# A change to a kernel

A Trainium2 kernel in raw Bass for eight cores. Each change is traced through the code before it is run; then its result is given, and at the end why.

## The inputs

From the reference program:

~~~python
kernel_name = 'mk_macaron_d2_jaxref_r8_4c7148'
~~~

The reference program's inputs, by name, type and shape, before any split over the cores:

~~~text
L0_attn_x_bld: float32 [8, 512, 128]
L0_attn_Wq: float32 [128, 16, 64]
L0_attn_Wkv_down: float32 [128, 32]
L0_attn_Wk_up: float32 [32, 16, 64]
L0_attn_Wv_up: float32 [32, 16, 64]
L0_attn_Wout: float32 [16, 64, 128]
L0_ffn_W1: float32 [128, 512]
L0_ffn_b1: float32 [512]
L0_ffn_W2: float32 [512, 128]
L0_ffn_b2: float32 [128]
L1_attn_W_attn: float32 [128, 384]
L1_attn_W_proj: float32 [128, 128]
L1_ffn_w_gate: float32 [352, 128]
L1_ffn_w_up: float32 [352, 128]
L1_ffn_w_down: float32 [128, 352]
~~~

## The kernel

This version passes the check below. Parts that the changes do not touch are left out, as marked.

~~~python
from contextlib import ExitStack
import numpy as np
import concourse.bass as bass
from concourse import mybir
F32 = mybir.dt.float32
F32R = mybir.dt.float32r
BF16 = mybir.dt.bfloat16
U32 = mybir.dt.uint32
ALU = mybir.AluOpType
ACT = mybir.ActivationFunctionType
AX = mybir.AxisListType.X
P = 128
CORES = 8
B, L, D = 1, 512, 128
T = L // P
INTER = 512
C1 = INTER // P
H = 16
G = 4
NG = H // G
LD, HD = 32, 64
HD2 = 8
# ... lines 23 to 27 left out
NEG = -1e30
ROWS = 96
UNITS = 10
PCOL = (0, 512, 1024, 896)
# ... lines 32 to 35 left out
NAT_PIECES = (((0, 3, 0),), ((0, 0, 0), (0, 2, 128)), ((1, 3, 0),), ((1, 0, 0), (1, 2, 128)),
              ((0, 1, 0), (1, 1, 256)))
MAIN_PIECES = (((0, 0, 0),), ((1, 0, 0),), ((0, 1, 0), (0, 3, 384)), ((1, 1, 0), (1, 3, 384)),
# ... lines 39 to 48 left out
        self.scale, self.inv, self.mg = scale, inv, mg
class LayerSems:
    def __init__(self, sem, i):
# ... lines 52 to 58 left out
        self.res = sem(f"l{i}_res")
# ... lines 60 to 66 left out
class AttentionSems(LayerSems):
    def __init__(self, sem, i):
        LayerSems.__init__(self, sem, i)
        self.q = sem(f"l{i}_q")
        self.qh = sem(f"l{i}_qh")
        self.ql = sem(f"l{i}_ql")
        self.nat = sem(f"l{i}_nat")
        self.mx = sem(f"l{i}_mx")
        self.ml = sem(f"l{i}_ml")
        self.mt = sem(f"l{i}_mt")
        self.mr = sem(f"l{i}_mr")
        self.main = sem(f"l{i}_main")
        self.ex = sem(f"l{i}_ex")
# ... lines 80 to 88 left out
        self.kh = sem(f"l{i}_kh")
        self.kl = sem(f"l{i}_kl")
        self.pk = sem(f"l{i}_pk")
        self.vp = sem(f"l{i}_vp")
        self.qst = [sem(f"l{i}_qst{j}") for j in range(2)] if i == 1 else None
# ... lines 94 to 106 stand in the diff
class Fp4Sems(LayerSems):
    def __init__(self, sem, i):
        LayerSems.__init__(self, sem, i)
# ... lines 110 to 135 left out
def wait(eng, sem, count):
    if count > 0:
        eng.wait_ge(sem, count)
# ... lines 139 to 141 left out
    for _ in range(times):
# ... lines 143 to 149 left out
        last = dve.bn_stats(k.stats[:, t, :], k.x[:, t, :])
# ... lines 151 to 156 left out
        last = dve.bn_aggr(k.mv[:, t, :], k.stats[:, t, :])
# ... lines 158 to 168 left out
        last = dve.tensor_scalar(k.nrm[:, t, :], k.x[:, t, :], k.mv[:, t, 0:1],
                                 k.rstd[:, t:t + 1], ALU.subtract, ALU.mult)
# ... lines 171 to 178 left out
        last = pe.transpose(bank[:, n * P:(n + 1) * P], src[:, t, :], k.ident[:, :])
    last.then_inc(s.tr, 1)
def turned(act, k, s, a, bank):
    act.wait_ge(s.tr, a + 1)
    act.activation(k.nT[:, cols_of(a)], bank[:, 0:HT * P], ACT.Copy).then_inc(s.nT, 1)
# ... lines 184 to 190 left out
        last = pe.matmul(out, k.w1[:, c * P:(c + 1) * P], k.nT[:, cols_of(a)],
                         start=True, stop=True)
# ... lines 193 to 208 left out
def mlp_bias(pool, k, s, a):
    pool.wait_ge(s.n, a + 1)
    pool.tensor_tensor(k.x[:, half_of(a), :], k.x[:, half_of(a), :],
                       k.b2[:, :].unsqueeze(1).to_broadcast([P, HT, D]), ALU.add).then_inc(s.xb, 1)
def mlp_residual(dve, k, s, a):
    dve.wait_ge(s.y, a + 1)
    dve.wait_ge(s.xb, a + 1)
    xs = k.x[:, half_of(a), :].rearrange("p t d -> p (t d)")
    dve.scalar_tensor_tensor(xs, k.bank[5 + 2 * a][:, 0:HT * P], 0.5, xs, ALU.mult, ALU.add)\
# ... lines 218 to 224 stand in the diff
    pair, u = divmod(n - PAIR_UNITS - 1, PAIR_UNITS)
    return pair if u == 0 and 0 <= pair < 2 * NG else None
def project_at(n):
    g, u = divmod(n - 4, UNITS)
    return g + 2 if u == 0 and 0 <= g < NG - 2 else None
def group_done(n, latent, after):
    g, u = divmod(n - main_lag(latent) - (UNITS - 1) - after, UNITS)
    return g if u == 0 and 0 <= g < NG else None
def steps(latent):
    return range(ALL_UNITS + main_lag(latent))
class Spare:
    def __init__(self, k):
        self.k, self.next = k, 0
    def take(self):
        i = self.next
# ... lines 240 to 254 stand in the diff
    lag = main_lag(latent)
    spare = Spare(k)
    free = [[], []]
    def take(*readers):
        i = spare.next
        for sem, count in free[i]:
            wait(pe, sem, count)
        free[i] = readers
        return spare.take()
# ... lines 264 to 275 stand in the diff
            if latent:
                pe.wait_ge(s.qst[g % 2], 48 * (g // 2 + 1))
                if g == 0:
                    pe.wait_ge(s.kl, 1)
# ... lines 280 to 287 stand in the diff
            j = 2 * (u // 5) + h
# ... lines 289 to 295 stand in the diff
            where, what = out[:, first:first + P], mask[:, :]
        else:
            step = diagonals[1] - first
            where = out[:, :].rearrange("p (n c) -> p n c", c=P)[:, first // P::step // P, :]
            what = mask[:, :].unsqueeze(1).to_broadcast([P, 2, P])
        return pe.matmul(where, k.ident_b[:, :], what, start=False, stop=True)
    def maxima(pair):
        out = take((s.ml, pair + 1))
        g, h = divmod(2 * pair, G)
# ... lines 305 to 338 stand in the diff
            for h in range(G):
                c = PCOL[j] + (t - j) * P
                last = row_sum(g, h, t, k.probs[:, g % 2, h, c:c + P],
                               (j, t) == (KEY_ORDER[0], 0) and (latent or g % SET == 0),
                               (j, t) == (KEY_ORDER[-1], T - 1) and g % SET == SET - 1)
# ... lines 344 to 350 stand in the diff
        for t in range(1, T):
            for h in range(G):
                last = row_sum(g, h, t, k.psum[:, g % 2, h, (t - 1) * P:t * P], False,
                               (g, t) == (SET - 1, T - 1))
        if g < NG - 2:
            last.then_inc(s.den, 1)
    def values(g, j):
        if j == KEY_ORDER[0]:
            if g < NG - 1:
                wait(pe, s.yt, g)
            else:
                pe.wait_ge(s.mx, ALL_UNITS)
            if latent:
                pe.wait_ge(s.ln, 1)
            else:
                pe.wait_ge(s.v, 1)
# ... lines 367 to 373 stand in the diff
            else:
                c = (G * g + h) * HD2
                val, pr = k.v5[:, j, c:c + 32], k.pdec
            w = L - j * P if latent else min(L - j * P, (T - 1) * P)
            parts = ((0, w, j == KEY_ORDER[0]),)
            if not latent and j == KEY_ORDER[1]:
                parts = ((0, w - P, False), (w - P, w, False))
            for c0, c1, first in parts:
                last = pe.matmul(k.bank[VALUE_BANKS[g]][h * 32:(h + 1) * 32, j * P + c0:j * P + c1], val,
                                 pr[:, g % 2, h, PCOL[j] + c0:PCOL[j] + c1],
                                 start=first, stop=(j == KEY_ORDER[-1]))
        if j == KEY_ORDER[-1]:
            last.then_inc(s.pv, 1)
    def project(g):
        out = take((s.qh, g + 1), (s.ql, g + 1))
        pe.matmul(out[:, :], k.wqk[:, g, :, :].rearrange("p c j -> p (c j)"), k.nT[:, :],
                  start=True, stop=True).then_inc(s.q, 1)
    def project_all(w, done, hi, lo):
        out = take((hi, 1), (lo, 1))
        pe.matmul(out[:, :], w[:, :], k.nT[:, :], start=True, stop=True).then_inc(done, 1)
# ... lines 394 to 397 left out
    def all_values():
        out = take((s.ln if latent else s.v, 1))
        w = LD if latent else D
        for t in range(T):
# ... lines 402 to 410 left out
        project(1)
    else:
        project_all(k.wk5, s.pk, s.kh, s.kl)
        project_all(k.wq5, s.q, s.qh, s.ql)
    if not latent:
# ... lines 416 to 427 stand in the diff
        pair = maxima_at(n)
        if pair is not None:
            maxima(pair)
        for i, j in enumerate(KEY_ORDER):
            g = group_done(n, latent, VALUES_AFTER[not latent] + 2 * i)
# ... lines 433 to 437 left out
        for i, j in enumerate(KEY_ORDER):
# ... lines 439 to 441 left out
        if n == ALL_UNITS + lag - 2:
            sums(NG - 1, KEY_ORDER[0])
        if n == ALL_UNITS + lag - 1 and latent:
            sums_of_tiles(NG - 2)
        if n == ALL_UNITS + SPREAD_AFTER:
            pe.wait_ge(s.mx, ALL_UNITS)
            pe.wait_ge(s.ml, 2 * NG)
            for a in HALVES:
                att_spread(pe, k, s, 0, a)
        if n < lag:
            warm(pe, k, 3, WARM["natural"])
    if latent:
        values(NG - 1, KEY_ORDER[0])
    for j in KEY_ORDER[1:]:
        sums(NG - 1, j)
    if not latent:
        for g in range(NG - 1):
            for i, j in enumerate(KEY_ORDER):
                if UNITS * g + lag + UNITS - 1 + VALUES_AFTER[1] + 2 * i >= ALL_UNITS + lag:
                    values(g, j)
        values(NG - 1, KEY_ORDER[0])
    for j in KEY_ORDER[1:]:
        values(NG - 1, j)
SET = 2
SPREAD_BANKS = ((6, 7), (0, 4))
SPREAD_AFTER = 6
TINY = 1e-30
def groups_of(which):
    return range(SET * which, SET * (which + 1))
def att_spread(pe, k, s, which, a):
    pe.wait_ge(s.rd, which + 1)
    if which == 1:
        pe.wait_ge(s.yt, NG - 1)
    out = k.bank[SPREAD_BANKS[which][a]]
    for n, g in enumerate(groups_of(which)):
        for m, t in enumerate(tiles_of(a)):
# ... lines 478 to 490 left out
def att_tail_tensor(pe, k, s, latent, after_half):
    pe.wait_ge(s.ex, ALL_UNITS)
# ... lines 493 to 502 left out
def att_scalar(act, k, s, latent, after_values=None):
    lag = main_lag(latent)
    spare = Spare(k)
    def maxima(pair):
        bank = spare.take()
        act.wait_ge(s.mt, pair + 1)
        wait(act, s.mst[pair % 2], 32 * (pair // 2))
        act.activation(k.mrow[:, 0, pair % 2, :], bank[0:2 * T, 0:P], ACT.Copy).then_inc(s.mr, 1)
    def exps(n):
        g, u = divmod(n, UNITS)
        if u == 0:
            wait(act, s.den, g - 1)
            if latent:
                wait(act, s.ps, 3 * (g - 1))
                wait(act, s.pv, g - 1)
            else:
                wait(act, s.dc, g - 1)
                wait(act, s.dd, g - 1)
        act.wait_ge(s.main, n + 1)
        src = k.bank[2 + u % 2]
        h, j, _ = MAIN_PIECES[u % 5][0]
        head = 2 * (u // 5) + h
        if j == 2:
            act.activation(k.probs[:, g % 2, head:head + 2, PCOL[2]:],
                           src[:, :].rearrange("p (h c) -> p h c", h=2), ACT.Exp).then_inc(s.ex, 1)
        else:
            act.activation(k.probs[:, g % 2, head, PCOL[j]:PCOL[j] + 512], src[:, :], ACT.Exp)\
               .then_inc(s.ex, 1)
    def project(g):
        bank = spare.take()
        act.wait_ge(s.q, g + 1)
        wait(act, s.qst[g % 2], 48 * (g // 2))
        act.activation(k.qpair[:, 2 * (g % 2), :], bank[:, :], ACT.Copy).then_inc(s.qh, 1)
    def project_all(i, done, hi):
# ... lines 537 to 548 stand in the diff
        act.activation(k.kst[0:ROWS, 0, :], bank[0:ROWS, :], ACT.Copy).then_inc(s.kh, 1)
    def all_values():
        bank = spare.take()
        act.wait_ge(s.vp, 1)
        if latent:
            act.activation(k.latn[:, :, :].rearrange("p t c -> p (t c)"),
                           bank[:, 0:T * LD], ACT.Copy).then_inc(s.ln, 1)
        else:
            act.activation(k.v5[:, :, 0:D], bank[:, :].rearrange("p (t c) -> p t c", t=T),
                           ACT.Copy).then_inc(s.v, 1)
    def weighted(g):
        act.wait_ge(s.pv, g + 1)
        act.activation(k.yT[:, g, :], k.bank[VALUE_BANKS[g]][:, :], ACT.Copy).then_inc(s.yt, 1)
# ... lines 562 to 567 left out
    else:
        project_all(0, s.pk, s.kh)
        project_all(2, s.q, s.qh)
# ... lines 571 to 580 stand in the diff
            exps(n - lag)
        g = project_at(n) if latent else None
        if g is not None:
            project(g)
        pair = maxima_at(n)
        if pair is not None:
            maxima(pair)
        g = group_done(n, latent, VALUES_AFTER[not latent] + 2 * T)
# ... lines 589 to 594 left out
def att_vector(dve, k, s, latent):
    spare = Spare(k)
    def top(n):
        g, u = divmod(n, UNITS)
        dve.wait_ge(s.nat, n + 1)
        src = k.bank[u % 2]
        j = 2 * (u // 5)
        pieces = NAT_PIECES[u % 5]
        if len({i for _, i, _ in pieces}) == 1:
            w = (pieces[0][1] + 1) * P
            last = dve.tensor_reduce(
                k.nmax[:, g % 2, j + pieces[0][0]:j + pieces[-1][0] + 1, pieces[0][1]],
                src[:, 0:len(pieces) * w].rearrange("p (h c) -> p h c", c=w), AX, ALU.max, negate=True)
        else:
            for h, i, c in pieces:
                last = dve.tensor_reduce(k.nmax[:, g % 2, j + h, i:i + 1], src[:, c:c + (i + 1) * P],
                                         AX, ALU.max, negate=True)
        last.then_inc(s.mx, 1)
    def low_maxima(pair):
        bank = spare.take()
        dve.wait_ge(s.mr, pair + 1)
        wait(dve, s.mst[pair % 2], 32 * (pair // 2))
        dve.tensor_tensor(k.mrow[:, 1, pair % 2, :], bank[0:2 * T, 0:P],
                          k.mrow[:, 0, pair % 2, :].bitcast(F32), ALU.subtract).then_inc(s.ml, 1)
    def project(g):
        bank = spare.take()
        dve.wait_ge(s.qh, g + 1)
        wait(dve, s.qst[g % 2], 48 * (g // 2))
        c = 2 * (g % 2)
        dve.tensor_tensor(k.qpair[:, c + 1, :], bank[:, :], k.qpair[:, c, :].bitcast(F32),
                          ALU.subtract).then_inc(s.ql, 1)
    def project_all(i, hi, lo):
        bank = spare.take()
        dve.wait_ge(hi, 1)
        dve.tensor_tensor(k.split[:, i + 1, :], bank[:, :], k.split[:, i, :].bitcast(F32),
                          ALU.subtract).then_inc(lo, 1)
    def latent_rows():
        bank = spare.take()
        dve.wait_ge(s.kh, 1)
        lo = k.kst[64:96, 0, :]
        dve.tensor_tensor(lo, bank[64:96, :], lo.bitcast(F32), ALU.subtract).then_inc(s.kl, 1)
    def decays(pair):
        g, heads = pair // 2, DVE_DECAYS[pair // 2]
        own = [h for h in heads if h // 2 == pair % 2]
        if own:
            decay(dve, k, s, g, own, s.dd if own[-1] == heads[-1] else None, PARTS)
    lag = main_lag(latent)
    if latent:
        project(0)
        latent_rows()
        project(1)
    else:
        project_all(0, s.kh, s.kl)
        project_all(2, s.qh, s.ql)
    spare.take()
    for n in steps(latent):
        if n < ALL_UNITS:
            top(n)
        g = project_at(n - 1) if latent else None
        if g is not None:
            project(g)
        pair = maxima_at(n - 1)
        if pair is not None:
            low_maxima(pair)
        if not latent:
            pair, u = divmod(n - lag - PAIR_UNITS - DECAY_AFTER, PAIR_UNITS)
# ... lines 661 to 665 left out
        for pair in (2 * NG - 2, 2 * NG - 1):
            decays(pair)
INVERSE_AT = 38
def att_inverse(dve, k, s, latent, which):
    dve.wait_ge(s.den, SET if which == 0 else NG - 1 if latent else NG)
    if which == 0:
        dve.wait_ge(k.row_masks, 1)
# ... lines 673 to 680 left out
    dve.scalar_tensor_tensor(k.rparts[:, :], k.rhigh[:, :].bitcast(F32), k.minus_low[:, :],
                             k.rden[:, :], ALU.mult, ALU.add).then_inc(s.rd, 1)
def att_normalise(dve, k, s, which):
    dve.wait_ge(s.yt, SET * (which + 1))
    for a in HALVES:
        dve.wait_ge(s.bc, 2 * which + a + 1)
        y = k.yT[:, SET * which:SET * (which + 1), cols_of(a)]
        dve.tensor_tensor(y, y, k.bank[SPREAD_BANKS[which][a]][:, :].rearrange("p (g c) -> p g c", g=SET),
                          ALU.mult).then_inc(s.yn, 1)
def att_residual(dve, k, s, a):
    dve.wait_ge(s.out, a + 1)
    xs = k.x[:, half_of(a), :].rearrange("p t d -> p (t d)")
    dve.tensor_tensor(xs, k.bank[2 + a][:, 0:HT * P], xs, ALU.add).then_inc(s.res, 1)
def decay(eng, k, s, g, heads, done, pieces):
    wait(eng, s.pv, g - 1)
    for pair in sorted({h // 2 for h in heads}):
        for c0, c1 in pieces:
            eng.wait_ge(s.ex, UNITS * g + PAIR_UNITS * pair + PIECE_UNITS[c1])
            for h in heads:
                if h // 2 == pair:
                    last = eng.tensor_tensor(k.pdec[:, g % 2, h, c0:c1], k.probs[:, g % 2, h, c0:c1],
                                             k.decay[:, c0:c1], ALU.mult)
# ... lines 703 to 729 stand in the diff
        pool.wait_ge(s.ps, n + 1)
        pool.tensor_tensor(out[:, :, P:], out[:, :, P:], p[:, :, PCOL[2]:PCOL[2] + 2 * P], ALU.add)\
            .then_inc(s.ps, 1)
        pool.wait_ge(s.ps, n + 2)
# ... lines 734 to 747 stand in the diff
    def copies(g):
        c, heads = 2 * (g % 2), slice(G * g, G * g + G)
        def high(r):
            sp.wait_ge(s.qh, g + 1)
            sp.dma_start(k.stack[r:r + LD, heads, :].bitcast(F32), k.qpair[:, c, :].bitcast(F32))\
              .then_inc(s.qst[g % 2], 16)
        def low():
            sp.wait_ge(s.ql, g + 1)
            sp.dma_start(k.stack[LD:2 * LD, heads, :].bitcast(F32), k.qpair[:, c + 1, :].bitcast(F32))\
              .then_inc(s.qst[g % 2], 16)
        return high, low
    def rows(pair):
        heads = slice(2 * pair, 2 * pair + 2)
        att_sync_maxima(sp, k, s, pair, [k.stack[ROWS + r:ROWS + r + 1, heads, :] for r in range(2)])
    for g in range(2):
        high, low = copies(g)
# ... lines 764 to 767 left out
    rows(0)
    high2(0)
    high2(2 * LD)
    rows(1)
    low2()
    rows(2)
    high3(0)
    high3(2 * LD)
    rows(3)
    low3()
    for pair in range(4, 2 * NG):
        rows(pair)
def att_sync_maxima(sp, k, s, pair, rows):
    for r, ready in enumerate((s.mr, s.ml)):
        sp.wait_ge(ready, pair + 1)
        sp.dma_start(rows[r].bitcast(F32), k.mrow[:, r, pair % 2, :].bitcast(F32))\
# ... lines 784 to 803 stand in the diff
def unit_h(a):
    return 2 + a
UNIT_BLOCKS = (HT * D // BLK,) * 2 + (HT * FI // BLK,) * 2
# ... lines 807 to 823 left out
def fp4_gate_up(pe, k, s, a, before):
    pe.wait_ge(s.nT, a + 1)
    wait(pe, s.hm, HT * a)
    if a == 0:
        pe.wait_ge(before.res, 2)
# ... lines 829 to 833 left out
def fp4_turn_product(pe, k, s, a):
    ready = rounded(pe, s, unit_h(a))
    wait(pe, s.hT, HT * a)
# ... lines 837 to 851 left out
def fp4_gate(act, k, s, a):
    wait(act, s.hm, HT * a)
# ... lines 854 to 856 left out
def fp4_copy_product(act, k, s, a):
    wait(act, s.dn, a)
    for n in range(HT):
        bank = k.bank[4 + n]
        act.wait_ge(s.ht, HT * a + n + 1)
        act.activation(k.hqT[0:FR, n, FT - 1, :], bank[0:FR, (FT - 1) * P:FT * P], ACT.Copy)
        act.activation(k.hqT[:, n, 0:FT - 1, :].rearrange("p c t -> p (c t)"),
                       bank[:, 0:(FT - 1) * P], ACT.Copy).then_inc(s.hT, 1)
def fp4_quantise(dve, s, unit, ready, src, xn, q, out):
    nb = src.shape[1] // HT
    tiles = tuple(enumerate((slice(0, nb), slice(nb, 2 * nb))))
# ... lines 868 to 877 left out
    for h, i in tiles:
        dve.wait_ge(s.dq, n + (h + 3))
        dve.reciprocal(q.inv[:, i], q.scale[:, i]).then_inc(s.dq, 1)
# ... lines 881 to 917 left out
def fp4_residual(dve, k, s, a):
    dve.wait_ge(s.dn, a + 1)
    xs = k.x[:, half_of(a), :].rearrange("p t d -> p (t d)")
    dve.scalar_tensor_tensor(xs, k.bank[7 - a][:, 0:HT * P], 0.5, xs, ALU.mult, ALU.add)\
       .then_inc(s.res, 1)
# ... lines 923 to 937 left out
def build(nc, a):
    ctx = ExitStack()
    with ctx:
        k = Buffers()
        def sb(name, shape, dt=F32):
            return ctx.enter_context(nc.sbuf_tensor(name, shape, dt))
        def sem(name):
            return ctx.enter_context(nc.semaphore(name))
        k.bank = [ctx.enter_context(nc.psum_tensor(f"bank{i}", [P, 512], F32)) for i in range(8)]
        k.x = sb("x", [P, T, D])
        k.ident = sb("ident", [P, P])
        k.ident_b = sb("ident_b", [P, P], BF16)
        k.mask_q = sb("mask_q", [P, P], BF16)
# ... lines 951 to 957 stand in the diff
        k.b2 = sb("b2", [P, D])
        k.wkv = sb("wkv", [P, 3, LD])
        k.wqk = sb("wqk", [P, NG, LD, G])
        k.wvo = sb("wvo", [P, NG, D])
        k.dsel = sb("dsel", [P, T * NG, LD])
        k.bsel = sb("bsel", [P, T * NG, P], F32R)
        k.wq5 = sb("wq5", [P, P])
# ... lines 965 to 971 stand in the diff
        k.stats = sb("stats", [P, T, 6])
        k.mv = sb("mv", [P, T, 2])
        k.ve = sb("ve", [P, T])
# ... lines 975 to 981 stand in the diff
        k.latn = sb("latn", [P, T, LD])
        k.v5 = sb("v5", [P, T, D + 32 - HD2])
# ... lines 984 to 992 stand in the diff
        k.rparts = sb("rparts", [P, P], F32R)
        k.minus_low = sb("minus_low", [P, 1])
        low = sb("low", [P, G, T * NG])
        k.gate_act = sb("gate_act", [P, 2])
        k.probs = sb("probs", [P, 2, G, PW])
        k.arena = sb("arena", [P, 2 * G * PW])
        k.pdec = k.arena[:, :].rearrange("p (a h c) -> p a h c", a=2, h=G)
        k.psum = k.arena[:, 2048:2048 + 2 * G * 3 * P].rearrange("p (a h c) -> p a h c", a=2, h=G)
# ... lines 1001 to 1017 left out
        def quant_buffers(n):
            nb = n // BLK
            return Quant(scale=cut(nb), inv=cut(nb), mg=cut(n).rearrange("p (n c) -> p n c", c=BLK))
# ... lines 1021 to 1023 left out
        flat = k.probs[:, :, :, :].rearrange("p a h c -> p (a h c)")
        cut = cutter(flat)
        wout = cut(H // 2, D)
        wqT, wkT, wvT = cut(H // 2, P), cut(H // 2, LD), cut(H // 2, LD)
        bsel_raw = cut(T * NG, P)
# ... lines 1029 to 1032 left out
        v, w_n = (w.rearrange("p (n c) -> p n c", c=BLK) for w in (w4, wn))
        on_blocks = [P, WCOLS // BLK, BLK]
        kinds = (MlpSems, AttentionSems, MlpSems, Fp4Sems, AttentionSems, Fp4Sems)
        S = [kinds[i](sem, i) for i in range(len(kinds))]
# ... lines 1037 to 1044 stand in the diff
        k.loaded, k.row_masks, k.ld_rest, k.act_w = (ld_x0, ld_x1), row_masks, ld_rest, act_w
        block = ctx.enter_context(nc.Block())
        x_dram = a["L0_attn_x_bld"].rearrange("b (t p) d -> p (b t) d", p=P)
        out_dram = a["out"].rearrange("b (t p) d -> p (b t) d", p=P)
        def load(eng, dst, src, done):
            eng.dma_start(dst, src).then_inc(done, 16)
        @block.sync
        def _(sp):
            load(sp, k.x[:, half_of(0), :], x_dram[:, half_of(0), :], ld_x0)
            load(sp, k.x[:, half_of(1), :], x_dram[:, half_of(1), :], ld_x1)
            load(sp, k.w1[:, :], a["L0_ffn_W1"], ld_mlp)
            sp.dma_start(k.b1[:, :], a["L0_ffn_b1"].rearrange("(c p) -> p c", p=P),
                         allow_slow_non_contiguous=True).then_inc(ld_mlp, 16)
            load(sp, k.w2[:, :, :], a["L0_ffn_W2"].rearrange("(c p) n -> p c n", p=P), ld_mlp)
            load(sp, k.b2[:, :], a["L0_ffn_b2"].rearrange("(o n) -> o n", o=1).to_broadcast([P, D]),
                 ld_mlp)
            for i in range(3):
                load(sp, k.wkv[:, i, :], a["L0_attn_Wkv_down"], ld_rest)
            sp.wait_ge(zeroed, 1)
            gate = w4[:, 0:FT * P].rearrange("p (c n) -> p c n", c=FT)
            up = w4[:, FT * P:2 * FT * P].rearrange("p (c n) -> p c n", c=FT)
            for w, n in ((gate, "L1_ffn_w_gate"), (up, "L1_ffn_w_up")):
                load(sp, w[:, 0:FT - 1, :], a[n][0:(FT - 1) * P, :].rearrange("(c p) n -> p c n", p=P),
                     ld_w4)
                load(sp, w[0:FR, FT - 1, :], a[n][(FT - 1) * P:FI, :], ld_w4)
            load(sp, w4[:, 2 * FT * P:], a["L1_ffn_w_down"], ld_w4)
            load(sp, wattn[:, :], a["L1_attn_W_attn"], ld_l4)
            load(sp, k.wv5[:, :], a["L1_attn_W_attn"][:, 2 * D:], ld_l4)
            load(sp, k.decay[:, :], a["decay"], ld_l4)
            sp.wait_ge(zeroed, 2)
            for h in range(H):
# ... lines 1076 to 1086 stand in the diff
                sp.dma_start(out_dram[:, half_of(h), :], k.x[:, half_of(h), :]).then_inc(stored, 16)
            sp.wait_ge(stored, 32)
        @block.gpsimd
        def _(pool):
            pool.memset(k.half_neg[:, :], -0.5)
            pool.memset(k.ident[:, :], 0.0).then_inc(by_pool, 1)
            pool.wait_ge(by_pool, 1)
            pool.affine_select(out=k.ident[:, :], in_=k.ident[:, :], compare_op=ALU.not_equal, fill=1.0,
                               base=0, pattern=[[-1, P]], channel_multiplier=1).then_inc(made, 1)
            pool.memset(w4, 0.0).then_inc(zeroed, 1)
# ... lines 1097 to 1099 left out
            pool.tensor_scalar(k.b2[:, :], k.b2[:, :], 0.5, 1.0, ALU.mult, ALU.mult)\
                .then_inc(by_pool, 1)
            pool.wait_ge(by_pool, 2)
            for h in HALVES:
                mlp_bias(pool, k, S[0], h)
            pool.memset(k.wp5[:, :, :], 0.0).then_inc(zeroed, 1)
            pool.memset(k.ident_b[:, :], 0.0)
            pool.memset(k.mask_q[:, :], 0.0)
            pool.memset(k.mask_k[:, :], 0.0)
# ... lines 1109 to 1115 stand in the diff
                pool.affine_select(out=k.ident_b[:, :], in_=k.ident_b[:, :], compare_op=ALU.not_equal,
                                   fill=1.0, base=0, pattern=[[-1, P]], channel_multiplier=1)\
                    .then_inc(picked, 1)
                pool.affine_select(out=k.mask_q[:, :], in_=k.mask_q[:, :], compare_op=ALU.is_ge,
                                   fill=NEG, base=0, pattern=[[-1, P]], channel_multiplier=1)\
                    .then_inc(picked, 1)
                pool.affine_select(out=k.mask_k[:, :], in_=k.mask_k[:, :], compare_op=ALU.is_ge,
                                   fill=NEG, base=0, pattern=[[1, P]], channel_multiplier=-1)\
                    .then_inc(picked, 1)
                pool.affine_select(out=low[:, :, :], in_=low[:, :, :], compare_op=ALU.not_equal, fill=-1.0,
                                   base=-T * NG, pattern=[[-32, G], [-1, T * NG]], channel_multiplier=1)\
                    .then_inc(picked, 1)
                ln_rstd(pool, k, S[1], 0)
                for part in range(2):
                    own = k.dsel[:, :, part * T * NG:(part + 1) * T * NG]
                    pool.affine_select(out=own, in_=own, compare_op=ALU.not_equal, fill=1.0, base=0,
                                       pattern=[[1, T * NG], [-1, T * NG]], channel_multiplier=0)\
                        .then_inc(picked, 1)
                ln_rstd(pool, k, S[1], 1)
                sel = bsel_raw[:, :, :].rearrange("p g (h c) -> p g h c", h=G)
                for part in range(2):
                    if part == 1:
                        pool.wait_ge(picked, 7)
                    pool.affine_select(out=sel, in_=sel, compare_op=ALU.not_equal, fill=1.0,
                                       base=-T * NG * part,
                                       pattern=[[-1, T * NG], [-32, G], [0, LD]], channel_multiplier=1)\
# ... lines 1142 to 1162 stand in the diff
            pool.tensor_tensor(wn, wn, wmg, ALU.subtract).then_inc(w4q, 1)
            pool.wait_ge(w4q, 2)
            pool.tensor_tensor(v, w_n, wscale.unsqueeze(2).to_broadcast(on_blocks), ALU.mult)\
# ... lines 1166 to 1184 left out
        def _(act):
# ... lines 1186 to 1191 left out
            act.wait_ge(made, 1)
# ... lines 1193 to 1208 left out
            act.activation(k.wvo[:, :, :].rearrange("p g d -> p (g d)"), k.bank[0][:, :], ACT.Copy)\
               .then_inc(act_w, 1)
            def selector():
                act.wait_ge(picked, 8)
                act.activation(k.bsel[:, :, :], bsel_raw[:, :, :], ACT.Copy)
            att_scalar(act, k, S[1], True, selector)
            act.wait_ge(ld_l4, 16 * (3 + H))
# ... lines 1216 to 1218 left out
            act.wait_ge(w4t, 1)
            for i in range(2):
                act.activation(k.wgu[:, i, :], k.bank[i][:, 0:FI], ACT.Copy)
# ... lines 1222 to 1227 stand in the diff
                                      wattn[:, c + LD:c + D].rearrange("p (g r) -> p g r", g=NG - 1),
                                      ACT.Copy, scale=scale)
            last.then_inc(act_w, 1)
# ... lines 1231 to 1236 left out
            act.activation(k.gate_act[:, 0:1], k.half_neg[:, 0:1], ACT.Silu)
            gated(S[3])
            act.activation(k.gate_act[:, 0:1], k.half_neg[:, 0:1], ACT.Exp)
            att_scalar(act, k, S[4], False)
            act.activation(k.gate_act[:, 0:1], k.half_neg[:, 0:1], ACT.Silu)
            gated(S[5])
        @block.vector
        def _(dve):
# ... lines 1245 to 1249 left out
            def scale_weights():
                dve.wait_ge(ld_w4, 80)
                link(dve.tensor_reduce(wscale, v, AX, ALU.max, apply_absolute_value=True))
                link(dve.tensor_scalar(wscale, wscale, 1.0 / 6.0, 1e-12, ALU.mult, ALU.max))
                link(dve.reciprocal(winv, wscale))
                link(dve.tensor_scalar(winv, winv, TIES_DOWN, None, ALU.mult))
            def magnify_weights():
                link(dve.tensor_tensor(w_n, v, winv.unsqueeze(2).to_broadcast(on_blocks), ALU.mult))
                link(dve.tensor_scalar(wmg.bitcast(U32), wn.bitcast(U32), 0x7F800000, None,
                                       ALU.bitwise_and))
                dve.tensor_scalar(wmg, wmg, 1.0, MAGIC, ALU.max, ALU.mult).then_inc(w_scaled, 1)
            def low_rows():
                dve.wait_ge(picked, 4)
# ... lines 1263 to 1271 stand in the diff
                for h in HALVES:
                    fp4_product(dve, k, s, h)
                for h in HALVES:
# ... lines 1275 to 1313 left out
        def _(pe):
            pe.wait_ge(made, 1)
            warm(pe, k, 0, WARM["start"])
            def score_weights(odd):
                rows = slice(odd * HD, (odd + 1) * HD)
# ... lines 1319 to 1333 left out
            for h in range(H):
                rows = slice((h % 2) * HD, (h % 2 + 1) * HD)
# ... lines 1336 to 1342 left out
            pe.wait_ge(picked, 6)
# ... lines 1344 to 1363 left out
            def gated(s, before, last):
# ... lines 1365 to 1371 left out
                for h in HALVES:
                    if h == 1:
                        pe.wait_ge(s.sg, 2 * HT)
                        warm(pe, k, 0, WARM["second"])
                    fp4_turn_product(pe, k, s, h)
                    fp4_down(pe, k, s, h)
            gated(S[3], S[2], False)
            warm(pe, k, 2, WARM["norm"])
# ... lines 1380 to 1386 stand in the diff
_WEIGHTS = ['L0_attn_Wq', 'L0_attn_Wkv_down', 'L0_attn_Wk_up', 'L0_attn_Wv_up',
            'L0_attn_Wout', 'L0_ffn_W1', 'L0_ffn_b1', 'L0_ffn_W2', 'L0_ffn_b2', 'L1_attn_W_attn',
            'L1_attn_W_proj', 'L1_ffn_w_gate', 'L1_ffn_w_up', 'L1_ffn_w_down']
def rows_of_head_pairs(name, w):
# ... lines 1391 to 1393 left out
    return w.reshape(w.shape[0], H // 2, 2 * HD).transpose(2, 1, 0)
def kernel(**inputs):
# ... lines 1396 to 1401 left out
    aps["L0_attn_x_bld"] = nc.dram_tensor("in_x", (B, L, D), F32, kind="ExternalInput").ap()
# ... lines 1403 to 1413 left out
~~~

## The check

Each version is built for the chip and then run in the instruction-level simulator with its race detector on. The run must end, and the outputs must be finite and agree with the reference within bounds. A version can fail by a data race, a semaphore race, a deadlock, NaN or inf, wrong values, a read of memory that it has not written, or a refusal by the build. The simulator fills memory that was never written with NaN and refuses most reads of bytes that still belong to an earlier tile. The race detector takes semaphore waits and drains, with what follows from them, as order. Queue order serves between TensorE's matmuls and transposes, except in the row-tile case below; on another engine it does not order a compute instruction's write after an earlier compute instruction's read, whatever the distance. It also counts as data races, when nothing orders them, two engines on one PSUM bank and 32-partition quadrant, reads included; two matmuls from different row tiles of one tiling mode into one bank and quadrant; and two Pool instructions in which different Q7 cores both read or both write the same 16 partitions, the cores being counted from each operand's start partition. A wait on an engine's compute instruction covers its earlier compute instructions. Most reads of SBUF or PSUM bytes last written under another tensor's name are refused, padding included.

## Change 1, to the kernel above

~~~diff
--- before.py
+++ after.py
@@ -94,13 +94,10 @@
         self.mst = [sem(f"l{i}_mst{j}") for j in range(2)]
         if i == 1:
             self.ps = sem(f"l{i}_ps")
-            self.mk = sem(f"l{i}_mk")
             self.ln = sem(f"l{i}_ln")
         else:
             self.kin = [sem(f"l{i}_kin{j}") for j in range(2)]
             self.qin = [sem(f"l{i}_qin{j}") for j in range(2)]
-            self.kz = sem(f"l{i}_kz")
-            self.kzp = sem(f"l{i}_kzp")
             self.dc = sem(f"l{i}_dc")
             self.dd = sem(f"l{i}_dd")
             self.v = sem(f"l{i}_v")
@@ -218,7 +215,8 @@
        .then_inc(s.res, 1)
 ALL_UNITS = NG * UNITS
 PAIR_UNITS = UNITS // 2
-PAIR_ROWS = 4
+TERMS = 4
+MAX_ROW = TERMS - 1
 def main_lag(latent):
     return 11 if latent else 13
 def maxima_at(n):
@@ -240,15 +238,13 @@
         self.next = 1 - i
         return self.k.bank[6 + i]
 VALUE_BANKS = (4,) * (NG - 1) + (1,)
-VALUES_AFTER = (3, 5)
+VALUES_AFTER = (2, 5)
 TILE_SUMS_AFTER = 10
 SUMS_AFTER = (-2, 1, 3, 3)
 KEY_ORDER = (0, 1, 3, 2)
 KEYS_DONE = (7, 9, 10, 9)
-PAIR_KEYS_DONE = (2, 4, 5, 4)
 DVE_DECAYS = ((3,), (3,), (1, 3), (2, 3))
 DECAY_AFTER = 2
-ACT_MASKS = 2
 def att_turn(pe, k, s, a):
     turn(pe, k, s, a, k.bank[4 + a], k.nrm, lambda n: pe.wait_ge(s.n, a + 1))
 def att_tensor(pe, k, s, latent):
@@ -264,12 +260,12 @@
     def queries(rows, g, j, c0, n):
         if latent:
             return k.stack[0:rows, G * g + j, c0:c0 + n]
-        return k.qpair[0:rows, g, c0:c0 + n]
+        return k.qpair[32 * j:32 * j + 32, g, c0:c0 + n]
     def keys(rows, g, j, c0, n):
         if latent:
             return k.kst[0:rows, 0, c0:c0 + n]
-        return k.stack[0:rows, G * g + j, c0:c0 + n]
-    def natural(n):
+        return k.kst[32 * j:32 * j + 32, g, c0:c0 + n]
+    def natural(n, mask=True):
         g, u = divmod(n, UNITS)
         out = k.bank[u % 2]
         if u == 0:
@@ -280,8 +276,7 @@
                     pe.wait_ge(k.act_w, 1)
             else:
                 pe.wait_ge(s.qin[g > 0], 16 * 3)
-                pe.wait_ge(s.kz, g + 1)
-                pe.wait_ge(s.kzp, g + 1)
+                pe.wait_ge(s.kin[g > 0], 16 * 3)
         wait(pe, s.mx, n - 1)
         pieces = NAT_PIECES[u % 5]
         for h, i, c in pieces:
@@ -289,7 +284,11 @@
             w = (i + 1) * P
             pe.matmul(out[:, c:c + w], queries(ROWS, g, j, i * P, P), keys(ROWS, g, j, 0, w),
                       start=(h, i, c) == pieces[0], stop=False)
-        forbid(out, [c + i * P for _, i, c in pieces], k.mask_q).then_inc(s.nat, 1)
+        if mask:
+            natural_mask(n)
+    def natural_mask(n):
+        u = n % UNITS
+        forbid(k.bank[u % 2], [c + i * P for _, i, c in NAT_PIECES[u % 5]], k.mask_q).then_inc(s.nat, 1)
     def forbid(out, diagonals, mask):
         first = diagonals[0]
         if len(diagonals) == 1:
@@ -305,34 +304,29 @@
         pe.wait_ge(s.mx, PAIR_UNITS * (pair + 1))
         pe.transpose(out[0:2 * T, 0:P], k.nmax[:, g % 2, h:h + 2, :].rearrange("p h t -> p (h t)"),
                      k.ident[:, :]).then_inc(s.mt, 1)
-    def main(n):
+    def main(n, mask=True):
         g, u = divmod(n, UNITS)
         out = k.bank[2 + u % 2]
         if u % PAIR_UNITS == 0:
             pe.wait_ge(s.mst[u // PAIR_UNITS], 32 * (g + 1))
         wait(pe, s.ex, n - 1)
-        pieces = MAIN_PIECES[u % 5]
-        for h, j, c in pieces:
+        for h, j, c in MAIN_PIECES[u % 5]:
             w = L - j * P
             head = 2 * (u // 5) + h
-            key_rows = ROWS + 2 if latent else ROWS + PAIR_ROWS * (1 + u // PAIR_UNITS)
-            last = pe.matmul(out[:, c:c + w], keys(key_rows, g, head, j * P, P),
-                             queries(key_rows, g, head, j * P, w),
-                             start=(h, j, c) == pieces[0], stop=latent and (h, j, c) == pieces[-1])
-        if latent:
-            last.then_inc(s.main, 1)
-            return
-        forbid(out, [c for _, _, c in MAIN_PIECES[u % 5]], k.mask_k).then_inc(s.main, 1)
+            key_rows = ROWS + 2
+            pe.matmul(out[:, c:c + w], keys(key_rows, g, head, j * P, P),
+                      queries(key_rows, g, head, j * P, w),
+                      start=(h, j, c) == MAIN_PIECES[u % 5][0], stop=False)
+        if mask:
+            main_mask(n)
+    def main_mask(n):
+        u = n % UNITS
+        forbid(k.bank[2 + u % 2], [c for _, _, c in MAIN_PIECES[u % 5]], k.mask_k).then_inc(s.main, 1)
     def row_sum(g, h, t, src, first, last):
         return pe.matmul(k.bank[5][h * 32:(h + 1) * 32, 0:P], k.dsel[:, t * NG + g, :], src,
                          start=first, stop=last)
-    def keys_masked(g, j):
-        pe.wait_ge(s.mk, 2 * T * g + T + KEY_ORDER.index(j) + 1)
     def sums(g, j):
-        if latent:
-            keys_masked(g, j)
-        else:
-            pe.wait_ge(s.ex, UNITS * g + KEYS_DONE[j])
+        pe.wait_ge(s.ex, UNITS * g + KEYS_DONE[j])
         if g >= SET and j == KEY_ORDER[0]:
             pe.wait_ge(s.dsb, 1)
         for t in range(j, T):
@@ -344,7 +338,7 @@
         if j == KEY_ORDER[-1]:
             last.then_inc(s.den, 1)
     def sums_of_tiles(g):
-        keys_masked(g, KEY_ORDER[-1])
+        pe.wait_ge(s.ex, UNITS * (g + 1))
         for h in range(G):
             row_sum(g, h, 0, k.probs[:, g % 2, h, 0:P], g == 0, False)
         pe.wait_ge(s.ps, 3 * (g + 1))
@@ -367,7 +361,7 @@
                 pe.wait_ge(s.dc, g + 1)
                 pe.wait_ge(s.dd, g + 1)
         if latent:
-            keys_masked(g, j)
+            pe.wait_ge(s.ex, UNITS * g + KEYS_DONE[j])
         for h in range(G):
             if latent:
                 val, pr = k.latn[:, j, :], k.probs
@@ -416,12 +410,16 @@
         all_values()
     warm(pe, k, 3, WARM["rows"][latent])
     for n in steps(latent):
+        together = not latent and lag <= n < ALL_UNITS
         if n < ALL_UNITS:
-            natural(n)
+            natural(n, mask=not together)
         if latent and n == 1:
             all_values()
         if n >= lag:
-            main(n - lag)
+            main(n - lag, mask=not together)
+        if together:
+            natural_mask(n)
+            main_mask(n - lag)
         g = project_at(n) if latent else None
         if g is not None:
             project(g)
@@ -537,12 +535,6 @@
         bank = spare.take()
         act.wait_ge(done, 1)
         act.activation(k.split[:, i, :], bank[:, :], ACT.Copy).then_inc(hi, 1)
-    def mask_keys(g):
-        act.wait_ge(s.kin[g > 0], 16 * 3)
-        for j in range(ACT_MASKS):
-            last = act.activation(k.stack[0:ROWS, G * g + j, :], k.kst[0:ROWS, g, :].bitcast(F32),
-                                  ACT.Copy, scale=k.hmask[0:ROWS, j:j + 1])
-        last.then_inc(s.kz, 1)
     def latent_rows():
         bank = spare.take()
         act.wait_ge(s.pk, 1)
@@ -571,10 +563,6 @@
     all_values()
     if after_values is not None:
         after_values()
-    if not latent:
-        act.wait_ge(k.row_masks, 2)
-        for g in range(NG):
-            mask_keys(g)
     copied = 0
     for n in steps(latent):
         if n >= lag:
@@ -703,27 +691,10 @@
     if done is not None:
         last.then_inc(done, 1)
 def att_gpsimd(pool, k, s, latent):
-    def mask_keys(g):
-        if g == 0:
-            pool.wait_ge(k.row_masks, 2)
-        pool.wait_ge(s.kin[g > 0], 16 * 3)
-        pool.tensor_tensor(k.gate_pool[:, g:g + 1], k.half_neg[:, 0:1], k.half_neg[:, 1:2],
-                           ALU.mult)
-        for j in range(ACT_MASKS, G):
-            last = pool.tensor_scalar(k.stack[0:ROWS, G * g + j, :],
-                                      k.kst[0:ROWS, g, :].bitcast(F32),
-                                      k.hmask[0:ROWS, j:j + 1], 1.0, ALU.mult, ALU.mult)
-        last.then_inc(s.kzp, 1)
-    def mask_keys_after(g, pair):
-        for j in KEY_ORDER:
-            diagonal = k.probs[:, g % 2, 2 * pair:2 * pair + 2, PCOL[j]:PCOL[j] + P]
-            pool.wait_ge(s.ex, UNITS * g + PAIR_UNITS * pair + PAIR_KEYS_DONE[j])
-            pool.affine_select(out=diagonal, in_=diagonal, compare_op=ALU.is_ge, fill=0.0, base=0,
-                               pattern=[[0, 2], [1, P]], channel_multiplier=-1).then_inc(s.mk, 1)
     def sum_tiles(g):
         n = 3 * g
         p, out = k.probs[:, g % 2, :, :], k.psum[:, g % 2, :, :]
-        pool.wait_ge(s.mk, 2 * T * (g + 1))
+        pool.wait_ge(s.ex, UNITS * (g + 1))
         wait(pool, s.den, g - 1)
         pool.tensor_tensor(out, p[:, :, P:L], p[:, :, PCOL[1]:PCOL[1] + 3 * P], ALU.add)\
             .then_inc(s.ps, 1)
@@ -734,14 +705,9 @@
         pool.tensor_tensor(out[:, :, 2 * P:], out[:, :, 2 * P:], p[:, :, PCOL[3]:PCOL[3] + P],
                            ALU.add).then_inc(s.ps, 1)
     if latent:
-        for g in range(NG):
-            for pair in range(2):
-                mask_keys_after(g, pair)
-            if g < NG - 1:
-                sum_tiles(g)
+        for g in range(NG - 1):
+            sum_tiles(g)
     else:
-        for g in range(NG):
-            mask_keys(g)
         for g in range(NG):
             decay(pool, k, s, g, [h for h in range(G) if h not in DVE_DECAYS[g]], s.dc, DECAYED)
 def att_sync(sp, k, s):
@@ -784,20 +750,20 @@
           .then_inc(s.mst[pair % 2], 16)
 def att_sync_all(sp, k, s):
     for part, groups in enumerate((slice(0, 1), slice(1, NG))):
-        for dst, i, high_rows, low_row, hi, lo, done in (
-                (k.kst, 0, (0, 32), 64, s.kh, s.kl, s.kin[part]),
-                (k.qpair, 2, (0, 64), 32, s.qh, s.ql, s.qin[part])):
+        for dst, i, high_terms, low_term, hi, lo, done in (
+                (k.kst, 0, (0, 1), 2, s.kh, s.kl, s.kin[part]),
+                (k.qpair, 2, (0, 2), 1, s.qh, s.ql, s.qin[part])):
             src = k.split[LD:P] if part else k.split[0:LD]
             sp.wait_ge(hi, 1)
-            for r in high_rows:
-                sp.dma_start(dst[r:r + LD, groups, :].bitcast(F32), src[:, i, :].bitcast(F32))\
+            for r in high_terms:
+                sp.dma_start(dst[r:P:TERMS, groups, :].bitcast(F32), src[:, i, :].bitcast(F32))\
                   .then_inc(done, 16)
             sp.wait_ge(lo, 1)
-            sp.dma_start(dst[low_row:low_row + LD, groups, :].bitcast(F32), src[:, i + 1, :].bitcast(F32))\
+            sp.dma_start(dst[low_term:P:TERMS, groups, :].bitcast(F32), src[:, i + 1, :].bitcast(F32))\
               .then_inc(done, 16)
     for pair in range(2 * NG):
-        r = ROWS + PAIR_ROWS * (pair % 2)
-        att_sync_maxima(sp, k, s, pair, [k.qpair[r + 2 * low:r + 2 * low + 2, pair // 2, :]
+        first = 64 * (pair % 2) + MAX_ROW
+        att_sync_maxima(sp, k, s, pair, [k.qpair[first + TERMS * low:first + TERMS * low + 33:32, pair // 2, :]
                                          for low in range(2)])
 def unit_x(a):
     return a
@@ -951,7 +917,6 @@
         k.mask_k = sb("mask_k", [P, P], BF16)
         k.half_neg = sb("half_neg", [P, T])
         k.gate_dve = sb("gate_dve", [P, 1])
-        k.gate_pool = sb("gate_pool", [P, NG])
         k.w1 = sb("w1", [P, INTER])
         k.w2 = sb("w2", [P, C1, D])
         k.b1 = sb("b1", [P, C1])
@@ -965,7 +930,7 @@
         k.wk5 = sb("wk5", [P, P])
         k.wv5 = sb("wv5", [P, D])
         k.wp5 = sb("wp5", [P, NG, D])
-        k.hmask = sb("hmask", [P, G])
+        k.max_keys = sb("max_keys", [P, 1])
         k.wgu = sb("wgu", [P, 2, FI])
         k.wdn = sb("wdn", [P, FT, D])
         k.decay = sb("decay", [P, PW])
@@ -975,7 +940,7 @@
         k.rstd = sb("rstd", [P, T])
         k.nrm = sb("nrm", [P, T, D])
         k.nT = sb("nT", [P, L])
-        k.stack = sb("stack", [ROWS + 2 * G, H, L], F32R)
+        k.stack = sb("stack", [ROWS + 2, H, L], F32R)
         k.qpair = sb("qpair", [P, 4, L], F32R)
         k.kst = sb("kst", [P, NG, L], F32R)
         k.split = sb("split", [P, 4, L], F32R)
@@ -984,9 +949,8 @@
         k.nmax = sb("nmax", [P, 2, G, T])
         k.mrow = sb("mrow", [2 * T, 2, 2, P], F32R)
         k.yT = sb("yT", [P, NG, L])
-        pat = sb("pat", [2 * G, G, L])
         wattn = sb("wattn", [P, 3 * D])
-        hm4 = sb("hm4", [P, 4, G])
+        own_rows = sb("own_rows", [P, G, 2])
         k.den_sb = sb("den_sb", [P, P])
         k.rden = sb("rden", [P, P])
         k.rhigh = sb("rhigh", [P, P], F32R)
@@ -1037,8 +1001,8 @@
         k.x_ready = [None] + [s.res for s in S[:-1]]
         ld_x0, ld_x1, ld_mlp, ld_qk, ld_att, ld_rest, ld_w4, ld_l4 = (
             sem(n) for n in ("ld_x0", "ld_x1", "ld_mlp", "ld_qk", "ld_att", "ld_rest", "ld_w4", "ld_l4"))
-        zeroed, made, picked, by_pool, placed, row_masks = (
-            sem(n) for n in ("zeroed", "made", "picked", "by_pool", "placed", "row_masks"))
+        zeroed, made, picked, by_pool, row_masks = (
+            sem(n) for n in ("zeroed", "made", "picked", "by_pool", "row_masks"))
         pe_w, act_w, dve_w, w_scaled, w4q, w4t = (
             sem(n) for n in ("pe_w", "act_w", "dve_w", "w_scaled", "w4q", "w4t"))
         stored = sem("stored")
@@ -1076,11 +1040,6 @@
                 load(sp, k.wp5[(h % G) * 32:(h % G) * 32 + HD2, h // G, :],
                      a["L1_attn_W_proj"][h * HD2:(h + 1) * HD2, :], ld_l4)
             att_sync(sp, k, S[1])
-            sp.wait_ge(S[1].res, 2)
-            sp.wait_ge(made, 2)
-            for g in range(NG):
-                sp.dma_start(k.stack[ROWS:ROWS + 2 * G, G * g:G * g + G, :].bitcast(F32),
-                             pat[:, :, :]).then_inc(placed, 16)
             att_sync_all(sp, k, S[4])
             for h in HALVES:
                 sp.wait_ge(S[-1].res, h + 1)
@@ -1109,7 +1068,7 @@
             pool.memset(bsel_raw[:, :, :], 0.0)
             pool.memset(low[:, :, :], 0.0)
             pool.memset(k.dsel[:, :, :], 0.0)
-            pool.memset(hm4[:, :, :], 1.0)
+            pool.memset(own_rows[:, :, :], 0.0)
             pool.memset(k.kst[:, 0, :].bitcast(F32), 1.0).then_inc(zeroed, 1)
             pool.wait_ge(zeroed, 3)
             def selectors():
@@ -1142,21 +1101,9 @@
                         .then_inc(picked, 1)
             selectors()
             pool.memset(k.v5[:, :, :], 0.0)
-            pool.affine_select(out=hm4[:, :, :], in_=hm4[:, :, :], compare_op=ALU.is_ge, fill=0.0, base=0,
-                               pattern=[[-32, 4], [-HD2, G]], channel_multiplier=1)\
-                .then_inc(by_pool, 1)
-            pool.wait_ge(by_pool, 3)
-            pool.affine_select(out=hm4[:, :, :], in_=hm4[:, :, :], compare_op=ALU.is_ge, fill=0.0,
-                               base=HD2 - 1, pattern=[[32, 4], [HD2, G]], channel_multiplier=-1)\
-                .then_inc(by_pool, 1)
-            pool.memset(pat[:, :, :], 0.0).then_inc(by_pool, 1)
-            for part in range(2):
-                pool.wait_ge(by_pool, 5 + part)
-                heads = pat[:, :, :].rearrange("p (a h) c -> p a h c", a=2)
-                pool.affine_select(out=heads, in_=heads,
-                                   compare_op=ALU.not_equal, fill=1.0, base=-2 * part,
-                                   pattern=[[-PAIR_ROWS, 2], [-1, 2], [0, L]], channel_multiplier=1)\
-                    .then_inc(by_pool if part == 0 else made, 1)
+            pool.affine_select(out=own_rows[:, :, :], in_=own_rows[:, :, :], compare_op=ALU.not_equal,
+                               fill=-2.0, base=-MAX_ROW, pattern=[[-32, G], [-TERMS, 2]],
+                               channel_multiplier=1).then_inc(by_pool, 1)
             pool.wait_ge(w_scaled, 1)
             pool.tensor_tensor(wn, wn, wmg, ALU.add).then_inc(w4q, 1)
             pool.wait_ge(w4q, 1)
@@ -1222,6 +1169,13 @@
             act.activation(k.wdn[0:FR, FT - 1, :], k.bank[4][0:FR, (FT - 1) * P:FT * P], ACT.Copy)
             act.activation(k.wdn[:, 0:FT - 1, :].rearrange("p c n -> p (c n)"),
                            k.bank[4][:, 0:(FT - 1) * P], ACT.Copy).then_inc(act_w, 1)
+            act.wait_ge(row_masks, 2)
+            for j in range(2):
+                act.wait_ge(S[1].qst[j], 48 * 2)
+            every = k.half_neg[:, 0:1].to_broadcast([P, NG * L])
+            act.activation(k.kst[:, :, :].rearrange("p g n -> p (g n)"), every, ACT.Copy,
+                           scale=k.max_keys[:, 0:1])
+            act.activation(k.qpair[:, :, :].rearrange("p g n -> p (g n)"), every, ACT.Copy, scale=0.0)
             for w, c, scale in ((k.wq5, 0, float(HD2) ** -0.5), (k.wk5, D, 1.0)):
                 act.activation(w[:, 0:LD], wattn[:, c:c + LD], ACT.Copy, scale=scale)
                 last = act.activation(w[:, LD:].rearrange("p (r g) -> p g r", g=NG - 1),
@@ -1263,9 +1217,9 @@
                 dve.tensor_reduce(k.minus_low[:, :], low[:, :, :].rearrange("p h i -> p (h i)"), AX, ALU.min)\
                    .then_inc(row_masks, 1)
             def head_rows():
-                dve.wait_ge(by_pool, 4)
-                dve.tensor_reduce(k.hmask[:, :], hm4[:, :, :].rearrange("p a h -> p h a"), AX, ALU.max)\
-                   .then_inc(row_masks, 1)
+                dve.wait_ge(by_pool, 3)
+                dve.tensor_reduce(k.max_keys[:, :], own_rows[:, :, :].rearrange("p a l -> p (a l)"), AX,
+                                  ALU.min).then_inc(row_masks, 1)
             def gated(s, after):
                 layer_norm(dve, k, s, 1)
                 fp4_scale_x(dve, k, s, 1)
@@ -1380,7 +1334,6 @@
             for h in HALVES:
                 att_turn(pe, k, S[4], h)
             pe.wait_ge(act_w, 3)
-            pe.wait_ge(placed, 64)
             att_tensor(pe, k, S[4], False)
             att_tail_tensor(pe, k, S[4], False, lambda: None)
             gated(S[5], S[4], True)
~~~

### Trace

1. The hunks in order.
 - Semaphores: `mk`, `kz`, `kzp` removed.
 - Constants: `PAIR_ROWS` replaced by `TERMS = 4`, `MAX_ROW = 3`; latent `VALUES_AFTER` goes 3 to 2; `PAIR_KEYS_DONE`, `ACT_MASKS` removed.
 - `queries`/`keys`: the dense layer reads `k.qpair` and `k.kst` at partitions `32 * j:32 * j + 32`.
 - `natural`/`main`: masks split off; the latent `main` now also masks on PE.
 - `sums`, `sums_of_tiles`, `values`: wait on `s.ex` instead of `s.mk`.
 - Step loop: `together` delays both masks.
 - Scalar, Pool: key masking and probability masking removed.
 - `att_sync_all`: DMA to every fourth partition; maxima go to two rows 32 apart.
 - Buffers: `gate_pool`, `hmask`, `pat`, `hm4` go; `max_keys`, `own_rows` come; `stack` loses six rows of partitions.
 - Setup: `placed` and its DMAs go; Pool builds `own_rows`; ACT fills `kst` and `qpair`; `head_rows` reduces into `max_keys`.

2. New constants and names. `own_rows` is zeroed before the `zeroed` increment to 3 and Pool waits for 3. The select puts -2.0 where p - 3 - 32a - 4l = 0, so at rows 3, 7, 35, 39, 67, 71, 99, 103. `by_pool` reaches 3 after the earlier 2, and `dve.wait_ge(by_pool, 3)` meets it. The minimum over the free axes is -2 on those rows and 0 elsewhere. ACT computes -0.5 times that: 1 or a signed zero. Every byte has a writer before its reader.

3. Row layout. For keys, terms 0, 1 and 2 come from high, high, low: `dst[r:P:TERMS]` gives rows r, r+4, ..., 32 rows, the same count as before. Queries have terms 0 and 2 high, 1 low. So the products are high·high, high·low, low·high, the intended three. Term 3 holds the maxima: pair 0 has `first = 3`, rows 3 and 35 for low = 0, and 7 and 39 for low = 1. Pair 1 has 67, 99 and 71, 103. These are the rows where the keys hold 1. Before the maxima arrive the query rows hold zero, so `natural` is not disturbed. Values agree.

4. Can the ACT fills overtake the earlier layer's readers? ACT waits `act.wait_ge(S[1].qst[j], 48 * 2)` for j = 0, 1, so the four groups' three copies each, 16 apiece, have read `qpair`. Apart from DVE's subtract in `latent_rows`, for which PE waits on `s.kl`, the latent `kst` readers are PE matmuls; ACT has by then waited on the later `s.main` counts in `exps`, whose matmuls follow every natural score. `kst` and `qpair` are then refilled by DMAs that wait on `s.kh`/`s.qh`, which ACT itself increments after waiting for projections that come after `act_w` 3. Those semaphores close it.

5. Do maxima DMAs hit rows that a natural matmul still reads? `maxima(pair)` waits `s.mx` at `PAIR_UNITS * (pair + 1)`, and DVE's `top` waits on `s.nat` of each of those units. Rows 3 and 35 belong to heads 0 and 1, which are exactly that pair's. Ordered. `main` at u = 0 and 5 waits `32 * (g + 1)` on the matching `mst`, ordered too.

6. Does delaying the masks deadlock? At n = 13, `natural(13)` waits `s.mx` 12, then `main(0)` waits `mst[0]` 32. Pair 0's `maxima` needs `mx` 5, from steps long issued. `natural_mask(13)` follows. At n = 39, `main(26)` waits `ex` 25, from mains already issued. At n = 40 onward, `together` is false and main masks itself. No wait needs a mask still held back.

7. Latent waits. `keys_masked` is replaced by `ex` counts: `UNITS * g + KEYS_DONE[j]`, for g = 0 and j = 0, 1, 3, 2: 7, 9, 9, 10. The mask now precedes the exponential, through `forbid`, which increments `s.main`. Pool's `sum_tiles` waits `ex` 10, 20, 30. Overwriting of `probs` in `exps` is still held by `den`, `ps`, `pv`. These close.

8. The matmuls in the dense layer now contract 32 rows, at partition 0, 32, 64 or 96, so each head is its own row tile. Do any two heads write one bank with nothing between? `natural` loops
 `for h, i, c in pieces:` with `j = 2 * (u // 5) + h` and
 `pe.matmul(out[:, c:c + w], queries(ROWS, g, j, i * P, P), keys(ROWS, g, j, 0, w), ...)`.
 - u = 0: one piece, head 0.
 - u = 1: `((0, 0, 0), (0, 2, 128))`, both head 0, one row tile.
 - u = 2 and 3: head 1 alone. Bank 0 passes from u = 0 to u = 2 through `wait(pe, s.mx, n - 1)`: at n = 2 it waits for 1, so DVE has read unit 0 after its mask matmul.
 - u = 4: `((0, 1, 0), (1, 1, 256))`. Head 0 uses partitions 0 to 31 and writes `bank0[:, 0:256]`; head 1 uses partitions 32 to 63 and writes `bank0[:, 256:512]`.

9. Follow u = 4. Both outputs cover 128 partitions, all four quadrants of bank 0. Both have K = 32 and 128 output rows, so the tiling mode is the same with row tiles 0 and 1. They are consecutive in the loop: no semaphore wait, no full-array matmul between; `natural_mask` comes after both. The Trainium skill's PSUM page states that different row tiles may not access one bank at the same time, that software must synchronise them, and that such a pair raises a collision error. Queue order does not serve across row tiles of one tiling mode in one bank and quadrant. Disjoint columns do not help, since the rule is by bank and quadrant.

10. Before the change this unit read rows starting at partition 0, so both pieces shared one row range and queue order sufficed. The same now occurs at u = 9, heads 2 and 3 (row tiles 2 and 3). The two-head unit in `main` is on a line left out, though `exps` handles `j == 2` with two heads from one bank, which fits the same pattern. `natural` alone suffices.

11. Remaining places: `stack` has 98 rows and the latent `main` uses `key_rows = 98`, in range. The diff drops `sp.wait_ge(S[1].res, 2)`, which guarded the `stack` write that went with it. Where `head_rows` is called is left out.

12. Weighing: arithmetic, fills and waits close. The pair of row tiles in bank 0 at dense unit n = 4 is met on every schedule, because the two matmuls are adjacent on one queue with no wait. The forecast is that the run is stopped by a data race on a PSUM bank.

Verdict before the run: it fails with a data race (chance of passing: 8 in 100).

### Result

The version failed with a data race.

~~~text
PsumBankConflict: PSUM bank conflict (core 0): PE WRITE(bank0) and the earlier PE WRITE(bank0) both use PSUM bank 0, partitions 0-31, and nothing orders them: the earlier instruction is PE instruction #670 and engine PE is only synchronized with PE instructions through #664. PSUM collision: two Tensor Engine matmuls from different row tiles (stationary operands at SBUF partitions 0 and 32, tiling mode 32x128) write the same PSUM bank quadrant (partitions 0-127 and 0-127) without ordering. The PE array runs different row tiles of one tiling mode concurrently; on trn2 this is NRT error 1004 (PSUM_COLLISION) at 4 or more fp32 columns per matmul and silently wrong sums at 1-2 columns.
Prior Instruction I-2456 :  PE Matmult wait:S[l4_mx]>=3 out=[dt.float32@bank0_set:[[512, 128], [1, 256]]] in=[dt.float32r@kst_set:[[2048, 32], [1, 256]], dt.float32r@qpair_set+128:[[2048, 32], [1, 128]]] start_tensor_calc=True stop_tensor_calc=False tile_size=(32, 128) tile_position=(0, 0) 
Current Instruction I-2457 :  PE Matmult out=[dt.float32@bank0_set+256:[[512, 128], [1, 256]]] in=[dt.float32r@kst_set+65536:[[2048, 32], [1, 256]], dt.float32r@qpair_set+65664:[[2048, 32], [1, 128]]] start_tensor_calc=False stop_tensor_calc=False tile_size=(32, 128) tile_position=(32, 0) 
~~~

## Trying a fix

Steps 8 and 9 found it: PE #670 is head 0's piece of unit 4 (tile_position (0, 0), start=True), I-2457 is head 1's at (32, 0), column 256. Masks follow both. Step 10's unit 9 matches; main's fifth unit likely does. A completion wait can separate the two heads' matmuls in such a unit.

~~~diff
--- before.py
+++ after.py
@@ -99,4 +99,5 @@
             self.kin = [sem(f"l{i}_kin{j}") for j in range(2)]
             self.qin = [sem(f"l{i}_qin{j}") for j in range(2)]
+            self.apart = sem(f"l{i}_apart")
             self.dc = sem(f"l{i}_dc")
             self.dd = sem(f"l{i}_dd")
@@ -266,4 +267,9 @@
             return k.kst[0:rows, 0, c0:c0 + n]
         return k.kst[32 * j:32 * j + 32, g, c0:c0 + n]
+    switched = [0]
+    def finish_head(last):
+        switched[0] += 1
+        last.then_inc(s.apart, 1)
+        pe.wait_ge(s.apart, switched[0])
     def natural(n, mask=True):
         g, u = divmod(n, UNITS)
@@ -283,5 +289,7 @@
             j = 2 * (u // 5) + h
             w = (i + 1) * P
-            pe.matmul(out[:, c:c + w], queries(ROWS, g, j, i * P, P), keys(ROWS, g, j, 0, w),
+            if not latent and h != pieces[0][0]:
+                finish_head(last)
+            last = pe.matmul(out[:, c:c + w], queries(ROWS, g, j, i * P, P), keys(ROWS, g, j, 0, w),
                       start=(h, i, c) == pieces[0], stop=False)
         if mask:
@@ -315,5 +323,7 @@
             head = 2 * (u // 5) + h
             key_rows = ROWS + 2
-            pe.matmul(out[:, c:c + w], keys(key_rows, g, head, j * P, P),
+            if not latent and h != MAIN_PIECES[u % 5][0][0]:
+                finish_head(last)
+            last = pe.matmul(out[:, c:c + w], keys(key_rows, g, head, j * P, P),
                       queries(key_rows, g, head, j * P, w),
                       start=(h, j, c) == MAIN_PIECES[u % 5][0], stop=False)
~~~

The first head's matmul raises `apart` on completion and PE waits for that count before the other head's matmul, so the two row tiles are ordered, and start=True clears the bits first. PE alone raises and waits, and each raise is on a matmul issued before its wait, so no deadlock arises. One semaphore is added where four went. Units of one bank are already ordered by `mx` and `ex`. The remaining risk is a second fault later in the dense layer, which the first run never reached. Chance of passing: 84 in 100.

The patched version passed the check.

The patched version passed the check but was not run on a chip. The patch cures the fault: head 1's matmul now starts only after head 0's has completed. It gives up the overlap of the two row tiles in units 4 and 9. The same guard in `main` rests on the fifth entry of `MAIN_PIECES`, which is left out; no run tested that hunk alone, so its need is not proven.

## Why change 1 failed

The deciding rule is on the Trainium skill's PSUM page: different row tiles may not access one PSUM bank at the same time, and software has to order them. Before the change every dense head's operands started at partition 0 of `k.qpair` and `k.stack`, so both pieces used one row tile and queue order was enough.

A chip would be harmed: the skill page reports error 1004 at four or more columns, and these matmuls write 256.

The trace in hindsight. Steps 8 and 9 decided it, and they hold.

The "later `s.main` counts" of step 4 are those of the mains from unit 28 on: the latent lag is 11, so `main(28)` is issued at n = 39, after `natural(39)`. The final `s.main` count of 40 covers every natural score.

Step 10 left `main`'s two-head unit to an unprinted line. The patched version guards that unit too, but a collision there was not seen in a run.

To carry over. When matmuls move from a shared start partition to one start partition per head, list every unit whose pieces come from two heads, and successive units of different heads on one bank, and check that different row tiles of one tiling mode do not write one PSUM bank and quadrant unordered, even at disjoint columns.
